# First trips of the transform, aggregate and expert loops peeled, with their start-of-stage waits left out

A Trainium2 kernel in raw Bass, reviewed for correctness before it was run.

## The reference

~~~python
import numpy as np
import jax
import jax.numpy as jnp
def _softmax(x, axis=-1):
    return jax.nn.softmax(x, axis=axis)
def _gelu(x):
    return jax.nn.gelu(x, approximate=True)
def _silu(x):
    return jax.nn.silu(x)
def _sigmoid(x):
    return jax.nn.sigmoid(x)
def _layernorm(x, axis=-1, eps=1e-05):
    m = jnp.mean(x, axis=axis, keepdims=True)
    v = jnp.var(x, axis=axis, keepdims=True)
    return (x - m) / jnp.sqrt(v + eps)
def _scatter_add(tgt, idx, src, axis=0):
    return tgt.at[idx].add(src)
def _segment_sum(src, seg, n):
    return jax.ops.segment_sum(src, seg, n)
kernel_name = 'mk_gnn_ffn_d2_gnn_r8_3aae04'
def setup_inputs(seed: int=0):
    np.random.seed(seed)
    _w = jnp.asarray
    def _rec_inputs():
        import jax
        import jax.numpy as jnp
        _gk = jax.random.key(seed)
        x = -8.776e-05 + 1 * jax.random.normal(jax.random.fold_in(_gk, 1), (2500, 256), jnp.float32)
        src = jax.random.randint(jax.random.fold_in(_gk, 2), (40000,), 0, 2500, jnp.int32)
        dst = jax.random.randint(jax.random.fold_in(_gk, 3), (40000,), 0, 2500, jnp.int32)
        _o = jnp.argsort(dst, stable=True)
        src = src[_o]
        dst = dst[_o]
        edge_type_8 = jax.random.randint(jax.random.fold_in(_gk, 12), (40000,), 0, 8, jnp.int32)
        return (x, src, dst, edge_type_8)
    x, src, dst, edge_type_8 = _rec_inputs()
    def _L0_gnn_setup():
        import jax, jax.numpy as jnp
        import numpy as np
        N_NODES = 2500
        N_EDGES = 40000
        D = 256
        R = 8
        def _xavier(key, shape):
            fan_in, fan_out = (shape[-2], shape[-1])
            bound = float(np.sqrt(6.0 / (fan_in + fan_out)))
            return jax.random.uniform(key, shape, jnp.float32, -bound, bound)
        def _rgcn_layer(x, W, self_w, b, src, dst, edge_type, num_nodes):
            xW = jnp.einsum('ni,rio->rno', x, W)
            msg = xW[edge_type, src]
            agg = jax.ops.segment_sum(msg, dst, num_segments=num_nodes)
            return agg + x @ self_w + b
        key = jax.random.key(seed)
        ks = jax.random.split(key, 10)
        x = jax.random.normal(ks[0], (N_NODES, D), jnp.float32)
        edge_index = jax.random.randint(ks[1], (2, N_EDGES), 0, N_NODES)
        edge_type = jax.random.randint(ks[2], (N_EDGES,), 0, R)
        W1 = _xavier(ks[3], (R, D, D))
        self_w1 = _xavier(ks[4], (D, D))
        b1 = jnp.zeros((D,), jnp.float32)
        W2 = _xavier(ks[5], (R, D, D))
        self_w2 = _xavier(ks[6], (D, D))
        b2 = jnp.zeros((D,), jnp.float32)
        return {'x': x, 'W1': W1, 'self_w1': self_w1, 'b1': b1, 'W2': W2, 'self_w2': self_w2, 'b2': b2, 'edge_index': edge_index, 'edge_type': edge_type}
    _L0_gnn_all = _L0_gnn_setup()
    _L0_gnn_in = {k: v for k, v in _L0_gnn_all.items() if k in ('W1', 'self_w1', 'b1', 'W2', 'self_w2', 'b2')}
    del _L0_gnn_all
    def _L0_ffn_setup():
        import jax, jax.numpy as jnp
        import numpy as np
        B, S, D, H, E, K = (8, 1024, 256, 1024, 8, 2)
        key = jax.random.key(seed)
        ks = jax.random.split(key, 7)
        s_in = 1.0 / np.sqrt(D)
        s_hid = 1.0 / np.sqrt(H)
        return {'x': jax.random.normal(ks[0], (B, S, D), dtype=jnp.float32), 'Wg': jax.random.uniform(ks[1], (E, D), jnp.float32, -s_in, s_in), 'bg': jax.random.uniform(ks[2], (E,), jnp.float32, -s_in, s_in), 'W1': jax.random.uniform(ks[3], (E, H, D), jnp.float32, -s_in, s_in), 'b1': jax.random.uniform(ks[4], (E, H), jnp.float32, -s_in, s_in), 'W2': jax.random.uniform(ks[5], (E, D, H), jnp.float32, -s_hid, s_hid), 'b2': jax.random.uniform(ks[6], (E, D), jnp.float32, -s_hid, s_hid)}
    _L0_ffn_all = _L0_ffn_setup()
    _L0_ffn_in = {k: v for k, v in _L0_ffn_all.items() if k in ('Wg', 'bg', 'W1', 'b1', 'W2', 'b2')}
    del _L0_ffn_all
    def _L1_gnn_setup():
        import jax, jax.numpy as jnp
        import numpy as np
        N_NODES = 12500
        N_EDGES = 200000
        D_IN = 256
        HID = 256
        def _gcn_layer(h_in, W, b, src, dst, norm, deg_inv, n):
            h = h_in @ W
            msg = h[src] * norm[:, None]
            agg = jax.ops.segment_sum(msg, dst, num_segments=n)
            return agg + h * deg_inv[:, None] + b
        key = jax.random.key(seed)
        ks = jax.random.split(key, 12)
        x = jax.random.normal(ks[0], (N_NODES, D_IN), dtype=jnp.float32)
        edge_index = jax.random.randint(ks[1], (2, N_EDGES), 0, N_NODES, dtype=jnp.int32)
        def lin(k, fan_in, fan_out):
            s = 1.0 / np.sqrt(fan_in)
            kw, kb = jax.random.split(k)
            W = jax.random.uniform(kw, (fan_in, fan_out), jnp.float32, -s, s)
            b = jax.random.uniform(kb, (fan_out,), jnp.float32, -s, s)
            return (W, b)
        W1, b1 = lin(ks[2], D_IN, HID)
        W2, b2 = lin(ks[3], HID, HID)
        W3, b3 = lin(ks[4], HID, HID // 2)
        Wp, bp = lin(ks[5], HID // 2, D_IN)
        return {'x': x, 'edge_index': edge_index, 'W1': W1, 'b1': b1, 'W2': W2, 'b2': b2, 'W3': W3, 'b3': b3, 'Wp': Wp, 'bp': bp}
    _L1_gnn_all = _L1_gnn_setup()
    _L1_gnn_in = {k: v for k, v in _L1_gnn_all.items() if k in ('W1', 'b1', 'W2', 'b2', 'W3', 'b3', 'Wp', 'bp')}
    del _L1_gnn_all
    def _L1_ffn_setup():
        import jax, jax.numpy as jnp
        import numpy as np
        TOP_K = 2
        LN_EPS = 1e-05
        key = jax.random.key(seed)
        ks = jax.random.split(key, 8)
        B, S, D, E, H = (16, 1024, 256, 8, 1024)
        x = jax.random.normal(ks[0], (B, S, D), dtype=jnp.float32)
        Wr = jax.random.normal(ks[1], (D, E), dtype=jnp.float32) * 0.1
        br = jnp.zeros((E,), dtype=jnp.float32)
        ln_g = jnp.ones((E, D), dtype=jnp.float32)
        ln_b = jnp.zeros((E, D), dtype=jnp.float32)
        W1 = jax.random.normal(ks[2], (E, D, H), dtype=jnp.float32) * (1.0 / np.sqrt(D))
        b1 = jnp.zeros((E, H), dtype=jnp.float32)
        W2 = jax.random.normal(ks[3], (E, H, D), dtype=jnp.float32) * (1.0 / np.sqrt(H))
        b2 = jnp.zeros((E, D), dtype=jnp.float32)
        return {'x': x, 'Wr': Wr, 'br': br, 'ln_g': ln_g, 'ln_b': ln_b, 'W1': W1, 'b1': b1, 'W2': W2, 'b2': b2}
    _L1_ffn_all = _L1_ffn_setup()
    _L1_ffn_in = {k: v for k, v in _L1_ffn_all.items() if k in ('Wr', 'br', 'ln_g', 'ln_b', 'W1', 'b1', 'W2', 'b2')}
    del _L1_ffn_all
    return {'x': x, 'src': src, 'dst': dst, 'edge_type_8': edge_type_8, 'L0_gnn_W1': _L0_gnn_in['W1'], 'L0_gnn_self_w1': _L0_gnn_in['self_w1'], 'L0_gnn_b1': _L0_gnn_in['b1'], 'L0_gnn_W2': _L0_gnn_in['W2'], 'L0_gnn_self_w2': _L0_gnn_in['self_w2'], 'L0_gnn_b2': _L0_gnn_in['b2'], 'L0_ffn_Wg': _L0_ffn_in['Wg'], 'L0_ffn_bg': _L0_ffn_in['bg'], 'L0_ffn_W1': _L0_ffn_in['W1'], 'L0_ffn_b1': _L0_ffn_in['b1'], 'L0_ffn_W2': _L0_ffn_in['W2'], 'L0_ffn_b2': _L0_ffn_in['b2'], 'L1_gnn_W1': _L1_gnn_in['W1'], 'L1_gnn_b1': _L1_gnn_in['b1'], 'L1_gnn_W2': _L1_gnn_in['W2'], 'L1_gnn_b2': _L1_gnn_in['b2'], 'L1_gnn_W3': _L1_gnn_in['W3'], 'L1_gnn_b3': _L1_gnn_in['b3'], 'L1_gnn_Wp': _L1_gnn_in['Wp'], 'L1_gnn_bp': _L1_gnn_in['bp'], 'L1_ffn_Wr': _L1_ffn_in['Wr'], 'L1_ffn_br': _L1_ffn_in['br'], 'L1_ffn_ln_g': _L1_ffn_in['ln_g'], 'L1_ffn_ln_b': _L1_ffn_in['ln_b'], 'L1_ffn_W1': _L1_ffn_in['W1'], 'L1_ffn_b1': _L1_ffn_in['b1'], 'L1_ffn_W2': _L1_ffn_in['W2'], 'L1_ffn_b2': _L1_ffn_in['b2']}
def reference(x, src, dst, edge_type_8, L0_gnn_W1, L0_gnn_self_w1, L0_gnn_b1, L0_gnn_W2, L0_gnn_self_w2, L0_gnn_b2, L0_ffn_Wg, L0_ffn_bg, L0_ffn_W1, L0_ffn_b1, L0_ffn_W2, L0_ffn_b2, L1_gnn_W1, L1_gnn_b1, L1_gnn_W2, L1_gnn_b2, L1_gnn_W3, L1_gnn_b3, L1_gnn_Wp, L1_gnn_bp, L1_ffn_Wr, L1_ffn_br, L1_ffn_ln_g, L1_ffn_ln_b, L1_ffn_W1, L1_ffn_b1, L1_ffn_W2, L1_ffn_b2):
    import jax
    import jax.numpy as jnp
    def _L0_gnn_ref(x, W1, self_w1, b1, W2, self_w2, b2, edge_index, edge_type):
        import jax, jax.numpy as jnp
        import numpy as np
        N_NODES = 2500
        N_EDGES = 40000
        D = 256
        R = 8
        def _xavier(key, shape):
            fan_in, fan_out = (shape[-2], shape[-1])
            bound = float(np.sqrt(6.0 / (fan_in + fan_out)))
            return jax.random.uniform(key, shape, jnp.float32, -bound, bound)
        def _rgcn_layer(x, W, self_w, b, src, dst, edge_type, num_nodes):
            xW = jnp.einsum('ni,rio->rno', x, W)
            msg = xW[edge_type, src]
            agg = jax.ops.segment_sum(msg, dst, num_segments=num_nodes)
            return agg + x @ self_w + b
        src, dst = (edge_index[0], edge_index[1])
        h = _rgcn_layer(x, W1, self_w1, b1, src, dst, edge_type, N_NODES)
        h = jax.nn.relu(h)
        out = _rgcn_layer(h, W2, self_w2, b2, src, dst, edge_type, N_NODES)
        return out
    def _L0_ffn_ref(x, Wg, bg, W1, b1, W2, b2):
        import jax, jax.numpy as jnp
        import numpy as np
        B, S, D, H, E, K = (8, 1024, 256, 1024, 8, 2)
        gate_scores = jnp.einsum('bsd,ed->bse', x, Wg) + bg
        topk_scores, topk_idx = jax.lax.top_k(gate_scores, K)
        topk_probs = jax.nn.softmax(topk_scores, axis=-1)
        combine = jnp.sum(topk_probs[..., None] * jax.nn.one_hot(topk_idx, E, dtype=x.dtype), axis=-2)
        out = jnp.zeros_like(x)
        for e in range(E):
            h = jax.nn.relu(jnp.einsum('bsd,hd->bsh', x, W1[e]) + b1[e])
            y = jnp.einsum('bsh,dh->bsd', h, W2[e]) + b2[e]
            out = out + combine[..., e:e + 1] * y
        return out
    def _L1_gnn_ref(x, edge_index, W1, b1, W2, b2, W3, b3, Wp, bp):
        import jax, jax.numpy as jnp
        import numpy as np
        N_NODES = 12500
        N_EDGES = 200000
        D_IN = 256
        HID = 256
        def _gcn_layer(h_in, W, b, src, dst, norm, deg_inv, n):
            h = h_in @ W
            msg = h[src] * norm[:, None]
            agg = jax.ops.segment_sum(msg, dst, num_segments=n)
            return agg + h * deg_inv[:, None] + b
        n = x.shape[0]
        src, dst = (edge_index[0], edge_index[1])
        deg = jax.ops.segment_sum(jnp.ones(src.shape[0], x.dtype), dst, num_segments=n) + 1.0
        dinv_sqrt = jax.lax.rsqrt(deg)
        norm = dinv_sqrt[src] * dinv_sqrt[dst]
        deg_inv = 1.0 / deg
        h = jax.nn.relu(_gcn_layer(x, W1, b1, src, dst, norm, deg_inv, n))
        h = jax.nn.relu(_gcn_layer(h, W2, b2, src, dst, norm, deg_inv, n))
        h = jax.nn.relu(_gcn_layer(h, W3, b3, src, dst, norm, deg_inv, n))
        return h @ Wp + bp
    def _L1_ffn_ref(x, Wr, br, ln_g, ln_b, W1, b1, W2, b2):
        import jax, jax.numpy as jnp
        import numpy as np
        TOP_K = 2
        LN_EPS = 1e-05
        B, S, D = x.shape
        N = B * S
        xt = x.reshape(N, D)
        logits = xt @ Wr + br
        probs = jax.nn.softmax(logits, axis=-1)
        top_p, top_idx = jax.lax.top_k(probs, TOP_K)
        weights = top_p / top_p.sum(axis=-1, keepdims=True)
        mu = xt.mean(axis=-1, keepdims=True)
        var = ((xt - mu) ** 2).mean(axis=-1, keepdims=True)
        xn = (xt - mu) * jax.lax.rsqrt(var + LN_EPS)
        xe = xn[None, :, :] * ln_g[:, None, :] + ln_b[:, None, :]
        h = jax.nn.gelu(jnp.einsum('end,edh->enh', xe, W1) + b1[:, None, :], approximate=False)
        y = jnp.einsum('enh,ehd->end', h, W2) + b2[:, None, :]
        y_tok = jnp.transpose(y, (1, 0, 2))
        sel = jnp.take_along_axis(y_tok, top_idx[:, :, None], axis=1)
        out = (weights[:, :, None] * sel).sum(axis=1)
        return out.reshape(B, S, D)
    edge_index = jnp.stack([src, dst])
    x = x + _L0_gnn_ref(_layernorm(x, axis=-1), L0_gnn_W1, L0_gnn_self_w1, L0_gnn_b1, L0_gnn_W2, L0_gnn_self_w2, L0_gnn_b2, edge_index, edge_type_8)
    x = x + _L0_ffn_ref(_layernorm(x, axis=-1)[None], L0_ffn_Wg, L0_ffn_bg, L0_ffn_W1, L0_ffn_b1, L0_ffn_W2, L0_ffn_b2)[0]
    x = x + _L1_gnn_ref(_layernorm(x, axis=-1), edge_index, L1_gnn_W1, L1_gnn_b1, L1_gnn_W2, L1_gnn_b2, L1_gnn_W3, L1_gnn_b3, L1_gnn_Wp, L1_gnn_bp)
    x = x + _L1_ffn_ref(_layernorm(x, axis=-1)[None], L1_ffn_Wr, L1_ffn_br, L1_ffn_ln_g, L1_ffn_ln_b, L1_ffn_W1, L1_ffn_b1, L1_ffn_W2, L1_ffn_b2)[0]
    return x
_drawn_inputs = setup_inputs
def setup_inputs(seed=0):
    import zlib
    import numpy as np
    out = dict(_drawn_inputs(seed))
    spreads = {'L0_gnn_b1': (0.0, 0.285),
     'L0_gnn_b2': (0.0, 0.8),
     'L1_ffn_br': (0.0, 2.0),
     'L1_ffn_ln_g': (1.0, 0.6),
     'L1_ffn_ln_b': (0.0, 2.0),
     'L1_ffn_b1': (0.0, 2.0),
     'L1_ffn_b2': (0.0, 2.0)}
    factors = {'L0_ffn_Wg': 5.254,
     'L0_ffn_bg': 8.0,
     'L0_ffn_W1': 6.145,
     'L0_ffn_b1': 23.971,
     'L0_ffn_W2': 4.933,
     'L0_ffn_b2': 60.059,
     'L1_gnn_W1': 8.0,
     'L1_gnn_b1': 8.0,
     'L1_gnn_W2': 8.0,
     'L1_gnn_b2': 8.0,
     'L1_gnn_W3': 8.0,
     'L1_gnn_b3': 56.63,
     'L1_gnn_Wp': 8.0,
     'L1_gnn_bp': 64.0,
     'L1_ffn_Wr': 6.467,
     'L1_ffn_W1': 8.0,
     'L1_ffn_W2': 8.0}
    for name, (base, spread) in spreads.items():
        noise = np.random.default_rng([zlib.crc32(name.encode()), seed]).standard_normal(out[name].shape)
        drawn = base * np.exp(spread * noise) if base else spread * noise
        out[name] = jnp.asarray(drawn.astype(out[name].dtype))
    for name, factor in factors.items():
        out[name] = (out[name] * factor).astype(out[name].dtype)
    return out
~~~

## The kernel before

This version passed the check below.

Parts that the change does not touch are left out, as marked.

~~~python
from contextlib import ExitStack, contextmanager
import concourse.bass as bass
from concourse import mybir
F32 = mybir.dt.float32
U32 = mybir.dt.uint32
I32 = mybir.dt.int32
ALU = mybir.AluOpType
ACT = mybir.ActivationFunctionType
AX = mybir.AxisListType
P = 128
NODES = 2500
D = 256
KD = D // P
TILES = -(-NODES // P)
NPAD = TILES * P
LAST = NODES - (TILES - 1) * P
EDGES = 40000
ETILES = -(-EDGES // P)
EFULL = EDGES // P
EREST = EDGES - EFULL * P
ECH = -(-ETILES // P)
ELASTCH = ETILES - (ECH - 1) * P
REL = 8
GSLOTS = 8
PAIRS = -(-(ETILES + TILES - 1) // GSLOTS) * GSLOTS
ACCW = D + 1
E = 8
H = 1024
HC = H // P
HB = H // 512
TOPK = 2
MTILES = (NPAD * TOPK + E * (P - 1)) // P
MTILES += MTILES % 2
SLOTS = MTILES * P
W1E = KD * H
W2E = HC * D
EPS = 1e-5
NEG = -3.0e38
SET = 44
class Chain:
    def __init__(self, eng, sem, base=0):
        self.eng, self.sem, self.base, self.n = eng, sem, base, 0
    def __call__(self, ins):
        ins.then_inc(self.sem, 1)
        self.n += 1
        self.eng.wait_ge(self.sem, self.base + self.n)
class Count:
    def __init__(self, sem):
        self.sem, self.base = sem, 0
def build(nc, a, out):
    with ExitStack() as ctx:
        Program(nc, a, out, ctx).run()
class Program:
    def __init__(self, nc, a, out, ctx):
        self.nc, self.a, self.out = nc, a, out
        def sb(name, shape, dt=F32):
            return ctx.enter_context(nc.sbuf_tensor(name, shape, dt))
        self.x = sb("x_all", [P, TILES * D])
        self.acc = sb("acc", [P, TILES * ACCW])
        self.big = sb("big", [P, E * (W1E + W2E)])
        self.w1 = self.big[:, 0:E * W1E]
        self.w2 = self.big[:, E * W1E:E * (W1E + W2E)]
        self.wgnn = self.big[:, 0:KD * REL * D]
# ... lines 64 to 85 left out
        self.spos = sb("slot_pos", [P, 2 * TILES], U32)
        self.texp = sb("tile_expert", [1, MTILES], I32)
        self.slots = sb("slots", [P, 2 * 2 * D + 2 * (H + D)])
        self.rowbuf = [self.slots[:, s * ACCW:(s + 1) * ACCW] for s in range(GSLOTS)]
# ... lines 90 to 93 left out
        self.ps = [ctx.enter_context(nc.psum_tensor(f"ps{b}", [P, 512], F32)) for b in range(8)]
        self.gate = ctx.enter_context(nc.semaphore("gate"))
        self.experts_loaded = ctx.enter_context(nc.semaphore("experts_loaded"))
        self.gathered = [Count(ctx.enter_context(nc.semaphore(f"gathered{s}"))) for s in range(GSLOTS)]
        self.y_stored = [Count(ctx.enter_context(nc.semaphore(f"y_stored{s}"))) for s in range(2)]
        self.sent = Count(ctx.enter_context(nc.semaphore("sent")))
        self.sets = [[ctx.enter_context(nc.semaphore(f"set{k}_{n}")) for n in range(SET)] for k in range(2)]
        self.turn = 0
        def dram(name, shape):
            return nc.dram_tensor(name, shape, F32, kind="Internal").ap()
# ... lines 104 to 109 left out
    def stage_block(self):
        own, other = self.sets[self.turn], self.sets[1 - self.turn]
        self.turn = 1 - self.turn
        free = iter(own)
        with self.nc.Block() as block:
            @block.sync
            def _(sp):
                sp.sem_clear(range(other[0].num, other[-1].num + 1))
            yield block, lambda *names: [next(free) for _ in names] if len(names) != 1 else next(free)
    def acc_tile(self, i, width=D):
        return self.acc[:, bass.ds(i * ACCW, width)]
    def x_tile(self, i):
        return self.x[:, bass.ds(i * D, D)]
    def run(self):
        a = self.a
# ... lines 125 to 157 left out
    def constants(self):
        nc = self.nc
        with self.stage_block() as (block, sem):
            base, loaded, zeroed, masked = sem("base", "loaded", "zeroed", "masked")
            @block.gpsimd
            def _(pool):
                nc.gpsimd.memset(self.x[:, (TILES - 1) * D:TILES * D], 0.0).then_inc(base, 1)
                nc.gpsimd.memset(self.scratch[:, 0:D], 0.0).then_inc(base, 1)
# ... lines 166 to 173 left out
                nc.gpsimd.iota(self.iota[:, :], [[1, PAIRS]], base=0, channel_multiplier=0,
                               allow_small_or_imprecise_dtypes=True)
                pool.wait_ge(masked, 2)
                nc.gpsimd.affine_select(out=self.ident[:, :], in_=self.ident[:, :], compare_op=ALU.not_equal,
                                        fill=1.0, base=0, pattern=[[-1, P]], channel_multiplier=1)
# ... lines 179 to 181 left out
            def _(sp):
# ... lines 183 to 186 left out
                sp.dma_start(self.x[0:LAST, (TILES - 1) * D:TILES * D], x[(TILES - 1) * P:NODES, :]).then_inc(loaded, 16)
                for t in range(MTILES):
                    sp.dma_start(self.xd[t * P:(t + 1) * P, :], self.scratch[:, 0:D]).then_inc(zeroed, 16)
                sp.wait_ge(loaded, 32)
                sp.wait_ge(zeroed, 16 * MTILES)
    def edge_pairs(self):
        nc, a = self.nc, self.a
        W = ECH * P
        with ExitStack() as ctx:
            sb = lambda n, s, d=F32: ctx.enter_context(nc.sbuf_tensor(n, s, d))
# ... lines 197 to 201 left out
            S = col(10 * W, ECH * PAIRS)
# ... lines 203 to 209 left out
            @block.gpsimd
            def _(pool):
                for r, fill in zip(raw, (NPAD - 1, 0, 0)):
                    nc.gpsimd.memset(r[:, (ECH - 1) * P:ECH * P], fill).then_inc(padded, 1)
# ... lines 214 to 258 left out
            @block.tensor
            def _(pe):
                t = nc.tensor
                pe.wait_ge(counted, 1)
                for c in range(ECH):
                    for d in range(c):
                        t.matmul(ps[0][:, c:c + 1], self.ones[:, :], n[:, d:d + 1], start=(d == 0), stop=False)
                    last = t.matmul(ps[0][:, c:c + 1], self.tri[0:rows[c], :], n[0:rows[c], c:c + 1], start=(c == 0), stop=True)
                last.then_inc(started, 1)
                pe.wait_ge(chosen, 1)
                for bank, m, lhs in ((1, P, g0), (2, P, srcf), (3, P, dp)):
                    for c in range(ECH):
# ... lines 271 to 280 left out
    def load(self, to, of, to2, of2, bias=None, rows=KD):
        nc = self.nc
        with self.stage_block() as (block, sem):
            loaded = sem("loaded")
            @block.sync
            def _(sp):
                n = 1
                if to is not None:
                    for k in range(KD):
                        sp.dma_start(to[:, k], of[:, k]).then_inc(loaded, 16)
                    n += KD
                v = to2.rearrange("p (k o) -> p k o", k=rows)
                sp.dma_start(v, of2.rearrange("(k p) o -> p k o", p=P)).then_inc(loaded, 16)
                if bias is not None:
                    sp.dma_start(self.bias[:, 0:bias.shape[0]], self.spread(bias)).then_inc(loaded, 16)
                    n += 1
                sp.wait_ge(loaded, 16 * n)
    def spread(self, row):
        return row.rearrange("(a n) -> a n", a=1).to_broadcast([P, row.shape[0]])
    def load_gate(self, w, bias):
        nc = self.nc
        with self.stage_block() as (block, sem):
            loaded = sem("loaded")
            @block.sync
# ... lines 305 to 308 left out
    def statistics(self, residual=False):
        nc = self.nc
        x3 = self.x[:, :].rearrange("p (t d) -> p t d", d=D)
        with self.stage_block() as (block, sem):
            link, variance, rooted = sem("link", "variance", "rooted")
            @block.vector
# ... lines 315 to 329 left out
            @block.scalar
            def _(act):
                self.root(act, variance, rooted)
    def root(self, act, ready, rooted):
        act.wait_ge(ready, 1)
        self.nc.scalar.activation(self.r3[:, :], self.r2[:, :], ACT.Sqrt).then_inc(rooted, 1)
    def inverse_root(self, dve, step, to, of, plus, ready, rooted):
# ... lines 337 to 345 left out
    def normed(self, to, i):
        return self.nc.vector.tensor_scalar(to, self.x_tile(i), self.mv[:, bass.ds(i * 2, 1)], self.rstd[:, bass.ds(i, 1)],
                                            ALU.subtract, ALU.mult)
    def prep_norm(self, i, s):
        return self.normed(self.hn[s][:, :], i)
    def prep_kept(self, i, s):
        self.normed(self.acc_tile(i), i)
        return self.normed(self.hn[s][:, :], i)
    def prep_sum(self, i, s):
        return self.nc.vector.tensor_tensor(self.hn[s][:, :], self.acc_tile(i), self.bias[:, :], ALU.add)
    def prep_scaled(self, i, s, width=D):
        return self.nc.vector.scalar_tensor_tensor(out=self.hn[s][:, 0:width], in0=self.acc_tile(i, width), scalar=self.dinv[:, bass.ds(i, 1)],
                                                   in1=self.bias[:, 0:width], op0=ALU.mult, op1=ALU.add)
    def prep_half(self, i, s):
        return self.prep_scaled(i, s, D // 2)
    def relation_groups(self):
        def self_term(ps, i, s):
            return self.nc.scalar.activation(self.acc_tile(i), ps, ACT.Copy)
        def relations(g):
            def put(ps, i, s):
                return self.nc.scalar.activation(self.stage[s][:, g * 512:(g + 1) * 512], ps, ACT.Copy)
            return put
        groups = [([self.wself[:, k * D:(k + 1) * D] for k in range(KD)], D, self_term)]
        for g in range(REL * D // 512):
            groups.append(([self.wgnn[:, k * REL * D + g * 512:k * REL * D + (g + 1) * 512] for k in range(KD)], 512, relations(g)))
        return groups
    def node_groups(self, width):
        def put(ps, i, s):
            return self.nc.scalar.activation(self.acc_tile(i, width), ps, ACT.Identity, scale=self.dinv[:, bass.ds(i, 1)])
        return [([self.wsmall[:, k * width:(k + 1) * width] for k in range(KD)], width, put)]
    def project_groups(self):
        def put(ps, i, s):
            return self.nc.scalar.activation(self.acc_tile(i), ps, ACT.Copy)
        return [([self.wsmall[:, 0:D]], D, put)]
    def gate_groups(self):
        def put(ps, i, s):
            return self.nc.scalar.activation(self.scratch[:, bass.ds(i * E, E)], ps, ACT.Copy)
        return [([self.wgate[:, k * E:(k + 1) * E] for k in range(KD)], E, put)]
    def transform(self, prep, groups, table, relu=False, chunks=KD):
        nc = self.nc
        ng = len(groups)
        width = groups[-1][1]
        staged = table is self.tab_rel
        psT, psM = self.ps[0:2], self.ps[2:2 + ng]
        with self.stage_block() as (block, sem):
            rows_ready, turned, hT_ready, stored = (
                [sem(f"{n}{s}") for s in range(2)] for n in ("rows_ready", "turned", "hT_ready", "stored"))
            bank_full, bank_free = ([sem(f"{n}{g}") for g in range(ng)] for n in ("bank_full", "bank_free"))
            @block.vector
            def _(dve):
                def tile(i, j, s):
                    prep(i, s).then_inc(rows_ready[s], 1)
                    dve.wait_ge(turned[s], j + 1)
                    if not (isinstance(j, int) and j == 0):
                        dve.sem_inc(self.gate, 1)
                        dve.wait_ge(bank_full[ng - 1], i - 1)
                    o, p = self.hT[s][:, 0:chunks * P], psT[s][:, 0:chunks * P]
                    if relu:
                        nc.vector.tensor_single_scalar(o, p, 0.0, ALU.max).then_inc(hT_ready[s], 1)
                    else:
                        nc.vector.tensor_copy(o, p).then_inc(hT_ready[s], 1)
                for s in range(2):
                    tile(s, 0, s)
                with dve.Fori(1, TILES // 2) as j:
                    for s in range(2):
                        tile(j * 2 + s, j, s)
            @block.tensor
            def _(pe):
                def turn(j, s):
                    pe.wait_ge(rows_ready[s], j + 1)
                    for k in range(chunks):
                        last = nc.tensor.transpose(psT[s][:, k * P:(k + 1) * P], self.hn[s][:, k * P:(k + 1) * P], self.ident[:, :])
                    last.then_inc(turned[s], 1)
                def multiply(i, j, s):
                    pe.wait_ge(hT_ready[s], j + 1)
                    for g, (w, n, _) in enumerate(groups):
                        pe.wait_ge(bank_free[g], i)
                        for k in range(chunks):
                            last = nc.tensor.matmul(psM[g][:, 0:n], self.hT[s][:, k * P:(k + 1) * P], w[k],
                                                    start=(k == 0), stop=(k == chunks - 1))
                        last.then_inc(bank_full[g], 1)
                turn(0, 0)
                with pe.Fori(0, TILES // 2 - 1) as j:
                    turn(j, 1)
                    multiply(j * 2, j, 0)
                    turn(j + 1, 0)
                    multiply(j * 2 + 1, j, 1)
                turn(TILES // 2 - 1, 1)
                multiply(TILES - 2, TILES // 2 - 1, 0)
                multiply(TILES - 1, TILES // 2 - 1, 1)
            @block.scalar
            def _(act):
                with act.Fori(0, TILES // 2) as j:
                    for s in range(2):
                        i = j * 2 + s
                        for g, (_, n, put) in enumerate(groups):
                            if staged and g == 1:
                                act.wait_ge(stored[s], j * 16)
                                act.sem_inc(self.gate, 1)
                            act.wait_ge(bank_full[g], i + 1)
                            act.sem_inc(self.gate, 1)
                            put(psM[g][:, 0:n], i, s).then_inc(bank_free[g], 1)
            @block.sync
            def _(sp):
                if table is None:
                    return
                with sp.Fori(0, TILES // 2) as j:
                    for s in range(2):
                        i = j * 2 + s
                        for g in range(ng):
                            sp.wait_ge(bank_free[g], i + 1)
                            sp.sem_inc(self.gate, 1)
                        if staged:
                            rows = table[bass.ds(i * (P * REL), P * REL), :].rearrange("(p r) d -> p (r d)", r=REL)
                            sp.dma_start(rows, self.stage[s]).then_inc(stored[s], 16)
                        else:
                            sp.dma_start(table[bass.ds(i * P, P), :], self.acc_tile(i, width)).then_inc(stored[s], 16)
                for s in range(2):
                    sp.wait_ge(stored[s], TILES // 2 * 16)
    def aggregate(self, table, gidx, width, count=False):
        nc = self.nc
        wide = width + 1 if count else width
        rounds, lag = PAIRS // GSLOTS, GSLOTS // 2
        with self.stage_block() as (block, sem):
            idx_ready, onehot_ready, summed, added = (
                [sem(f"{n}{s}") for s in range(GSLOTS)] for n in ("idx_ready", "onehot_ready", "summed", "added"))
            gathered, before = [g.sem for g in self.gathered], [g.base for g in self.gathered]
            for g in self.gathered:
                g.base += 16 * rounds
            @block.scalar
            def _(act):
                with act.Fori(0, rounds) as i:
                    for s in range(GSLOTS):
                        act.wait_ge(gathered[s], i * 16 + before[s])
                        act.sem_inc(self.gate, 1)
                        nc.scalar.activation(self.idx[s][:, :], gidx[:, bass.ds(i * GSLOTS + s, 1)], ACT.Copy).then_inc(idx_ready[s], 1)
            @block.gpsimd
            def _(pool):
                with pool.Fori(0, rounds) as i:
                    for s in range(GSLOTS):
                        pool.wait_ge(summed[s], i)
                        pool.sem_inc(self.gate, 1)
                        pool.wait_ge(idx_ready[s], i + 1)
                        pool.sem_inc(self.gate, 1)
                        nc.gpsimd.indirect_dma_start(self.rowbuf[s][:, 0:width], None, table,
                                                     bass.IndirectOffsetOnAxis(ap=self.idx[s][:, :], axis=0)).then_inc(gathered[s], 16)
            @block.vector
            def _(dve):
                def onehot(i, s):
                    nc.vector.tensor_scalar(self.onehot[s][:, :], self.iota[:, 0:P], self.rel[:, bass.ds(i * GSLOTS + s, 1)], None,
                                            ALU.is_equal).then_inc(onehot_ready[s], 1)
                def add(i, s, first=False):
                    b = dve.value_load(self.bucket[0:1, bass.ds(i * GSLOTS + s, 1)], min_val=0, max_val=TILES - 1)
                    to = self.acc_tile(b, wide)
                    dve.wait_ge(summed[s], i + 1)
                    dve.sem_inc(self.gate, 1)
                    if not first:
                        dve.wait_ge(added[s - 1], i + 1 if s else i)
                    nc.vector.tensor_tensor(to, to, self.ps[s][:, 0:wide], ALU.add).then_inc(added[s], 1)
                def round_(i, first=False):
                    for s in range(GSLOTS):
                        onehot(i, s)
                        if s >= lag:
                            add(i, s - lag, first and s == lag)
                        elif not first:
                            add(i - 1, s + lag)
                round_(0, first=True)
                with dve.Fori(1, rounds) as i:
                    round_(i)
                for s in range(lag, GSLOTS):
                    add(rounds - 1, s)
            @block.tensor
            def _(pe):
                with pe.Fori(0, rounds) as i:
                    for s in range(GSLOTS):
                        pe.wait_ge(onehot_ready[s], i + 1)
                        pe.sem_inc(self.gate, 1)
                        pe.wait_ge(added[s], i)
                        pe.sem_inc(self.gate, 1)
                        pe.wait_ge(gathered[s], i * 16 + (before[s] + 16))
                        nc.tensor.matmul(self.ps[s][:, 0:wide], self.onehot[s][:, :], self.rowbuf[s][:, 0:wide],
                                         start=True, stop=True).then_inc(summed[s], 1)
    def degrees(self):
        nc = self.nc
        with self.stage_block() as (block, sem):
            link, degree, rooted = sem("link", "degree", "rooted")
            @block.vector
            def _(dve):
                counts = self.acc[:, :].rearrange("p (t w) -> p t w", w=ACCW)[:, :, D:ACCW]
                self.inverse_root(dve, Chain(dve, link), self.dinv, counts, 1.0, degree, rooted)
            @block.scalar
            def _(act):
                self.root(act, degree, rooted)
    def load_experts(self, m):
        a, pre = self.a, f"L{m}_ffn_"
        with self.stage_block() as (block, _):
            @block.scalar
            def _(act):
                for e in range(E):
                    act.dma_start(self.w1[:, e * W1E:(e + 1) * W1E].rearrange("p (k h) -> p k h", k=KD),
                                  a[pre + "W1t"][e].rearrange("(k p) h -> p k h", p=P)).then_inc(self.experts_loaded, 16)
                    act.dma_start(self.w2[:, e * W2E:(e + 1) * W2E].rearrange("p (c d) -> p c d", c=HC),
                                  a[pre + "W2t"][e].rearrange("(c p) d -> p c d", p=P)).then_inc(self.experts_loaded, 16)
    def route(self, m):
        nc, n = self.nc, TILES * E
        sc = self.scratch
        names = ("eq", "oh1", "oh2", "m2nd", "both", "tot", "sa", "sb", "excl", "pos")
        eq, oh1, oh2, rest, both, tot, sa, sb_, excl, pos = (sc[:, (k + 1) * n:(k + 2) * n] for k in range(len(names)))
        L = sc[:, 0:n]
# ... lines 555 to 559 left out
        ni = sc[:, at:at + E].bitcast(I32)
        row = [sc[0:1, at + E + k * MTILES:at + E + (k + 1) * MTILES] for k in range(2)]
        g3 = lambda t: t.rearrange("p (t e) -> p t e", e=E)
        over = lambda t: t.rearrange("p (t o) -> p t o", o=1).broadcast_to([P, TILES, E])
        per = lambda t: t.rearrange("p (o e) -> p o e", o=1).broadcast_to([P, TILES, E])
        with self.stage_block() as (block, sem):
            link, loaded, to_exp, exp_done, masked, ranked = sem("link", "loaded", "to_exp", "exp_done", "masked", "ranked")
            @block.sync
            def _(sp):
                sp.dma_start(gb, self.spread(self.a[("L0_ffn_bg", "L1_ffn_br")[m]])).then_inc(loaded, 16)
            @block.scalar
            def _(act):
                act.wait_ge(to_exp, 1)
                if m == 0:
                    nc.scalar.activation(t1, t1, ACT.Exp).then_inc(exp_done, 1)
# ... lines 575 to 577 left out
            def _(dve):
# ... lines 579 to 631 left out
                for k, oh in enumerate((oh1, oh2)):
                    step(v.tensor_tensor(eq, oh, pos, ALU.mult))
                    step(v.tensor_reduce(t1, g3(eq), AX.X, ALU.add))
                    step(v.tensor_copy(self.spos[:, k * TILES:(k + 1) * TILES], t1))
                step(v.tensor_scalar(row[0], self.iota[0:1, 0:MTILES], a[0:1, 0:1], None, ALU.is_ge))
                for e in range(1, E - 1):
                    step(v.scalar_tensor_tensor(out=row[e % 2], in0=self.iota[0:1, 0:MTILES], scalar=a[0:1, e:e + 1],
                                                in1=row[(e - 1) % 2], op0=ALU.is_ge, op1=ALU.add))
                step(v.tensor_copy(self.texp[:, :], row[(E - 2) % 2]))
            @block.tensor
            def _(pe):
                pe.wait_ge(masked, 1)
                nc.tensor.matmul(self.ps[0][:, 0:n], self.tri[:, :], both, start=True, stop=True)
                nc.tensor.matmul(self.ps[1][:, 0:n], self.ones[:, :], both, start=True, stop=True).then_inc(ranked, 1)
    def dispatch(self):
        nc = self.nc
        with self.stage_block() as (block, _):
            sent = self.sent.sem
            self.sent.base += 16 * TOPK * TILES
            @block.gpsimd
            def _(pool):
                for k in range(TOPK):
                    for t in range(TILES):
                        c = k * TILES + t
                        nc.gpsimd.indirect_dma_start(self.xd, bass.IndirectOffsetOnAxis(ap=self.spos[:, c:c + 1], axis=0),
                                                     self.acc[:, t * ACCW:t * ACCW + D], None).then_inc(sent, 16)
                pool.wait_ge(sent, self.sent.base)
    def experts(self, m):
        nc, a = self.nc, self.a
        affine = m == 1
        func = (ACT.Relu, ACT.Gelu)[m]
        psH, psX, psG, psY = self.ps[0:2], self.ps[2], self.ps[3:5], self.ps[5:7]
        with self.stage_block() as (block, sem):
            brow = [self.slots[:, s * (H + D):(s + 1) * (H + D)] for s in range(2)]
            rows = [self.slots[:, 2 * (H + D) + s * D:2 * (H + D) + (s + 1) * D] for s in range(4)]
            xin, yout = rows[0:2], rows[2:4]
            h, hT, xT = self.scratch[:, 0:H], self.scratch[:, H:2 * H], self.hT[0][:, :]
            lng, lnb = (self.hn[0][:, k * E * KD:(k + 1) * E * KD] for k in range(2))
            x_in, bias_in, y_ready = ([sem(f"{k}{s}") for s in range(2)] for k in ("x_in", "bias_in", "y_ready"))
            y_stored, before = [y.sem for y in self.y_stored], self.y_stored[0].base
            for y in self.y_stored:
                y.base += MTILES // 2 * 16
            x_turned, xT_ready, h_full, h_ready, h_turned, hT_ready, y_full, ln_loaded = (
                sem(k) for k in ("x_turned", "xT_ready", "h_full", "h_ready", "h_turned", "hT_ready", "y_full", "ln_loaded"))
            def expert(eng, i):
                return eng.value_load(self.texp[0:1, bass.ds(i, 1)], min_val=0, max_val=E - 1)
            @block.sync
            def _(sp):
                if affine:
                    sp.dma_start(lng, a["L1_ffn_lngT"]).then_inc(ln_loaded, 16)
                    sp.dma_start(lnb, a["L1_ffn_lnbT"]).then_inc(ln_loaded, 16)
                def fetch(i, j, s):
                    e = expert(sp, i)
                    if not (isinstance(j, int) and j == 0):
                        sp.wait_ge(x_turned, i - 1)
                        sp.sem_inc(self.gate, 1)
                    sp.dma_start(xin[s][:, 0:D], self.xd[bass.ds(i * P, P), :]).then_inc(x_in[s], 16)
                    if not (isinstance(j, int) and j == 0):
                        sp.wait_ge(y_ready[s], j)
                        sp.sem_inc(self.gate, 1)
                    sp.dma_start(brow[s][:, :], a[f"L{m}_ffn_b12"][bass.ds(e, 1), :].to_broadcast([P, H + D])).then_inc(bias_in[s], 16)
                for s in range(2):
                    fetch(s, 0, s)
                with sp.Fori(1, MTILES // 2) as j:
                    for s in range(2):
                        fetch(j * 2 + s, j, s)
            @block.gpsimd
            def _(pool):
                with pool.Fori(0, MTILES // 2) as j:
                    for s in range(2):
                        pool.wait_ge(y_ready[s], j + 1)
                        pool.sem_inc(self.gate, 1)
                        pool.dma_start(self.yd[bass.ds((j * 2 + s) * P, P), :], yout[s][:, 0:D]).then_inc(y_stored[s], 16)
                for s in range(2):
                    pool.wait_ge(y_stored[s], self.y_stored[s].base)
            @block.tensor
            def _(pe):
                def turn_x(j, s):
                    pe.wait_ge(x_in[s], j * 16 + 16)
                    for k in range(KD):
                        last = nc.tensor.transpose(psX[:, k * P:(k + 1) * P], xin[s][:, k * P:(k + 1) * P], self.ident[:, :])
                    last.then_inc(x_turned, 1)
                def up(i):
                    e = expert(pe, i)
                    pe.wait_ge(xT_ready, i + 1)
                    pe.sem_inc(self.gate, 1)
                    for b in range(HB):
                        for k in range(KD):
# ... lines 720 to 723 left out
                def turn_h(i):
                    pe.wait_ge(h_ready, i + 1)
                    for c in range(HC):
                        last = nc.tensor.transpose(psG[c // 4][:, (c % 4) * P:(c % 4 + 1) * P], h[:, c * P:(c + 1) * P], self.ident[:, :])
                    last.then_inc(h_turned, 1)
                def down(i, s):
                    e = expert(pe, i)
                    pe.wait_ge(hT_ready, i * 2 + 2)
                    pe.sem_inc(self.gate, 1)
                    for c in range(HC):
                        last = nc.tensor.matmul(psY[s][:, 0:D], hT[:, c * P:(c + 1) * P], self.w2[:, bass.ds(e * W2E + c * D, D)],
                                                start=(c == 0), stop=(c == HC - 1))
                    last.then_inc(y_full, 1)
                pe.wait_ge(self.experts_loaded, 16 * 2 * E * (m + 1))
                turn_x(0, 0)
                up(0)
                turn_x(0, 1)
                turn_h(0)
                with pe.Fori(0, MTILES // 2 - 1) as j:
                    i = j * 2
                    up(i + 1)
# ... lines 745 to 750 left out
                    turn_h(i + 2)
                up(MTILES - 1)
                down(MTILES - 2, 0)
                turn_h(MTILES - 1)
                down(MTILES - 1, 1)
            @block.vector
            def _(dve):
                def take_x(i):
                    e = expert(dve, i) if affine else None
                    dve.wait_ge(x_turned, i + 1)
                    if affine:
                        dve.sem_inc(self.gate, 1)
                    for k in range(KD):
                        o, p = xT[:, k * P:(k + 1) * P], psX[:, k * P:(k + 1) * P]
                        if affine:
                            last = nc.vector.tensor_scalar(o, p, lng[:, bass.ds(e * KD + k, 1)], lnb[:, bass.ds(e * KD + k, 1)], ALU.mult, ALU.add)
                        else:
                            last = nc.vector.tensor_copy(o, p)
                    last.then_inc(xT_ready, 1)
                def take_h(i, j, s):
                    dve.wait_ge(bias_in[s], j * 16 + 16)
                    dve.sem_inc(self.gate, 1)
                    dve.wait_ge(h_full, i + 1)
                    for b in range(HB):
                        last = nc.vector.tensor_tensor(h[:, b * 512:(b + 1) * 512], psH[b][:, :], brow[s][:, b * 512:(b + 1) * 512], ALU.add)
                    last.then_inc(h_ready, 1)
                def take_y(i, j, s):
                    dve.wait_ge(y_stored[s], j * 16 + before)
                    dve.sem_inc(self.gate, 1)
                    dve.wait_ge(y_full, i + 1)
                    nc.vector.tensor_tensor(yout[s][:, 0:D], psY[s][:, 0:D], brow[s][:, H:H + D], ALU.add).then_inc(y_ready[s], 1)
                if affine:
                    dve.wait_ge(ln_loaded, 32)
                take_x(0)
                take_h(0, 0, 0)
                take_x(1)
                with dve.Fori(0, MTILES // 2 - 1) as j:
                    i = j * 2
                    take_h(i + 1, j, 1)
                    take_x(i + 2)
                    take_y(i, j, 0)
                    take_h(i + 2, j + 1, 0)
                    take_x(i + 3)
                    take_y(i + 1, j, 1)
                take_h(MTILES - 1, MTILES // 2 - 1, 1)
                take_y(MTILES - 2, MTILES // 2 - 1, 0)
                take_y(MTILES - 1, MTILES // 2 - 1, 1)
            @block.scalar
            def _(act):
                def take_g(i, first=False):
                    act.wait_ge(h_turned, i + 1)
                    for b in range(2):
                        if not first and b == 0:
                            act.sem_inc(self.gate, 1)
                            act.wait_ge(y_full, i)
                        nc.scalar.activation(hT[:, b * 512:(b + 1) * 512], psG[b][:, :], func).then_inc(hT_ready, 1)
                take_g(0, True)
                with act.Fori(1, MTILES) as i:
                    take_g(i)
    def combine(self):
        nc = self.nc
        with self.stage_block() as (block, sem):
            added = sem("added")
            fetched, before = [g.sem for g in self.gathered], [g.base for g in self.gathered]
            for g in self.gathered:
                g.base += 16 * TOPK * TILES // GSLOTS
            @block.gpsimd
            def _(pool):
                for c in range(TOPK * TILES):
                    s = c % GSLOTS
                    if c >= GSLOTS:
                        pool.wait_ge(added, c - GSLOTS + 1)
                    nc.gpsimd.indirect_dma_start(self.rowbuf[s][:, 0:D], None, self.yd,
                                                 bass.IndirectOffsetOnAxis(ap=self.spos[:, c:c + 1], axis=0)).then_inc(fetched[s], 16)
            @block.vector
            def _(dve):
                for c in range(TOPK * TILES):
                    s, t = c % GSLOTS, c % TILES
                    dve.wait_ge(fetched[s], before[s] + 16 * (c // GSLOTS + 1))
                    if c >= TILES:
                        dve.wait_ge(added, c - TILES + 1)
                    x = self.x[:, t * D:(t + 1) * D]
                    nc.vector.scalar_tensor_tensor(out=x, in0=self.rowbuf[s][:, 0:D], scalar=self.wcomb[:, c:c + 1], in1=x,
                                                   op0=ALU.mult, op1=ALU.add).then_inc(added, 1)
    def moe(self, m):
        self.route(m)
# ... lines 837 to 839 left out
    def store_out(self):
        nc = self.nc
        with self.stage_block() as (block, sem):
            stored = sem("stored")
            @block.sync
# ... lines 845 to 850 left out
def kernel(**inputs):
# ... lines 852 to 870 left out
    a = {k: nc.dram_tensor(f"in_{k}", v.shape, mybir.dt.from_np(v.dtype), kind="ExternalInput").ap() for k, v in arrays.items()}
    out = nc.dram_tensor("out", (NODES, D), F32, kind="ExternalOutput").ap()
    build(nc, a, out)
    r = run_bass_kernel_spmd(nc, [{f"in_{k}": v for k, v in arrays.items()}], core_ids=[0])
    return r.results[0]["out"]
~~~

## The change

Several pipelined loops waited in their first trip on a semaphore value that already held when the stage began: zero, or the total left by an earlier stage. The change adds a helper `later` and moves loop bodies into `pair` and `round_`. The first trip is then issued with Python integers and without those waits, and the hardware loop starts at 1. Work, order and steady-state synchronisation are meant to stay the same, with fewer sequencer instructions at the start of each stage.

~~~diff
--- before.py
+++ after.py
@@ -36,8 +36,10 @@
 W2E = HC * D
 EPS = 1e-5
 NEG = -3.0e38
 SET = 44
+def later(i):
+    return not (isinstance(i, int) and i == 0)
 class Chain:
     def __init__(self, eng, sem, base=0):
         self.eng, self.sem, self.base, self.n = eng, sem, base, 0
     def __call__(self, ins):
@@ -395,9 +397,9 @@
             def _(dve):
                 def tile(i, j, s):
                     prep(i, s).then_inc(rows_ready[s], 1)
                     dve.wait_ge(turned[s], j + 1)
-                    if not (isinstance(j, int) and j == 0):
+                    if later(j):
                         dve.sem_inc(self.gate, 1)
                         dve.wait_ge(bank_full[ng - 1], i - 1)
                     o, p = self.hT[s][:, 0:chunks * P], psT[s][:, 0:chunks * P]
                     if relu:
@@ -418,34 +420,41 @@
                     last.then_inc(turned[s], 1)
                 def multiply(i, j, s):
                     pe.wait_ge(hT_ready[s], j + 1)
                     for g, (w, n, _) in enumerate(groups):
-                        pe.wait_ge(bank_free[g], i)
+                        if later(i):
+                            pe.wait_ge(bank_free[g], i)
                         for k in range(chunks):
                             last = nc.tensor.matmul(psM[g][:, 0:n], self.hT[s][:, k * P:(k + 1) * P], w[k],
                                                     start=(k == 0), stop=(k == chunks - 1))
                         last.then_inc(bank_full[g], 1)
-                turn(0, 0)
-                with pe.Fori(0, TILES // 2 - 1) as j:
+                def pair(j):
                     turn(j, 1)
                     multiply(j * 2, j, 0)
                     turn(j + 1, 0)
                     multiply(j * 2 + 1, j, 1)
+                turn(0, 0)
+                pair(0)
+                with pe.Fori(1, TILES // 2 - 1) as j:
+                    pair(j)
                 turn(TILES // 2 - 1, 1)
                 multiply(TILES - 2, TILES // 2 - 1, 0)
                 multiply(TILES - 1, TILES // 2 - 1, 1)
             @block.scalar
             def _(act):
-                with act.Fori(0, TILES // 2) as j:
+                def pair(j):
                     for s in range(2):
                         i = j * 2 + s
                         for g, (_, n, put) in enumerate(groups):
-                            if staged and g == 1:
+                            if staged and g == 1 and later(j):
                                 act.wait_ge(stored[s], j * 16)
                                 act.sem_inc(self.gate, 1)
                             act.wait_ge(bank_full[g], i + 1)
                             act.sem_inc(self.gate, 1)
                             put(psM[g][:, 0:n], i, s).then_inc(bank_free[g], 1)
+                pair(0)
+                with act.Fori(1, TILES // 2) as j:
+                    pair(j)
             @block.sync
             def _(sp):
                 if table is None:
                     return
@@ -473,23 +482,31 @@
             for g in self.gathered:
                 g.base += 16 * rounds
             @block.scalar
             def _(act):
-                with act.Fori(0, rounds) as i:
+                def round_(i):
                     for s in range(GSLOTS):
-                        act.wait_ge(gathered[s], i * 16 + before[s])
-                        act.sem_inc(self.gate, 1)
+                        if later(i):
+                            act.wait_ge(gathered[s], i * 16 + before[s])
+                            act.sem_inc(self.gate, 1)
                         nc.scalar.activation(self.idx[s][:, :], gidx[:, bass.ds(i * GSLOTS + s, 1)], ACT.Copy).then_inc(idx_ready[s], 1)
+                round_(0)
+                with act.Fori(1, rounds) as i:
+                    round_(i)
             @block.gpsimd
             def _(pool):
-                with pool.Fori(0, rounds) as i:
+                def round_(i):
                     for s in range(GSLOTS):
-                        pool.wait_ge(summed[s], i)
-                        pool.sem_inc(self.gate, 1)
+                        if later(i):
+                            pool.wait_ge(summed[s], i)
+                            pool.sem_inc(self.gate, 1)
                         pool.wait_ge(idx_ready[s], i + 1)
                         pool.sem_inc(self.gate, 1)
                         nc.gpsimd.indirect_dma_start(self.rowbuf[s][:, 0:width], None, table,
                                                      bass.IndirectOffsetOnAxis(ap=self.idx[s][:, :], axis=0)).then_inc(gathered[s], 16)
+                round_(0)
+                with pool.Fori(1, rounds) as i:
+                    round_(i)
             @block.vector
             def _(dve):
                 def onehot(i, s):
                     nc.vector.tensor_scalar(self.onehot[s][:, :], self.iota[:, 0:P], self.rel[:, bass.ds(i * GSLOTS + s, 1)], None,
@@ -515,17 +532,21 @@
                 for s in range(lag, GSLOTS):
                     add(rounds - 1, s)
             @block.tensor
             def _(pe):
-                with pe.Fori(0, rounds) as i:
+                def round_(i):
                     for s in range(GSLOTS):
                         pe.wait_ge(onehot_ready[s], i + 1)
                         pe.sem_inc(self.gate, 1)
-                        pe.wait_ge(added[s], i)
-                        pe.sem_inc(self.gate, 1)
+                        if later(i):
+                            pe.wait_ge(added[s], i)
+                            pe.sem_inc(self.gate, 1)
                         pe.wait_ge(gathered[s], i * 16 + (before[s] + 16))
                         nc.tensor.matmul(self.ps[s][:, 0:wide], self.onehot[s][:, :], self.rowbuf[s][:, 0:wide],
                                          start=True, stop=True).then_inc(summed[s], 1)
+                round_(0)
+                with pe.Fori(1, rounds) as i:
+                    round_(i)
     def degrees(self):
         nc = self.nc
         with self.stage_block() as (block, sem):
             link, degree, rooted = sem("link", "degree", "rooted")
@@ -681,13 +702,13 @@
                     sp.dma_start(lng, a["L1_ffn_lngT"]).then_inc(ln_loaded, 16)
                     sp.dma_start(lnb, a["L1_ffn_lnbT"]).then_inc(ln_loaded, 16)
                 def fetch(i, j, s):
                     e = expert(sp, i)
-                    if not (isinstance(j, int) and j == 0):
+                    if later(j):
                         sp.wait_ge(x_turned, i - 1)
                         sp.sem_inc(self.gate, 1)
                     sp.dma_start(xin[s][:, 0:D], self.xd[bass.ds(i * P, P), :]).then_inc(x_in[s], 16)
-                    if not (isinstance(j, int) and j == 0):
+                    if later(j):
                         sp.wait_ge(y_ready[s], j)
                         sp.sem_inc(self.gate, 1)
                     sp.dma_start(brow[s][:, :], a[f"L{m}_ffn_b12"][bass.ds(e, 1), :].to_broadcast([P, H + D])).then_inc(bias_in[s], 16)
                 for s in range(2):
@@ -774,25 +795,29 @@
                     for b in range(HB):
                         last = nc.vector.tensor_tensor(h[:, b * 512:(b + 1) * 512], psH[b][:, :], brow[s][:, b * 512:(b + 1) * 512], ALU.add)
                     last.then_inc(h_ready, 1)
                 def take_y(i, j, s):
-                    dve.wait_ge(y_stored[s], j * 16 + before)
-                    dve.sem_inc(self.gate, 1)
+                    if later(j):
+                        dve.wait_ge(y_stored[s], j * 16 + before)
+                        dve.sem_inc(self.gate, 1)
                     dve.wait_ge(y_full, i + 1)
                     nc.vector.tensor_tensor(yout[s][:, 0:D], psY[s][:, 0:D], brow[s][:, H:H + D], ALU.add).then_inc(y_ready[s], 1)
-                if affine:
-                    dve.wait_ge(ln_loaded, 32)
-                take_x(0)
-                take_h(0, 0, 0)
-                take_x(1)
-                with dve.Fori(0, MTILES // 2 - 1) as j:
+                def pair(j):
                     i = j * 2
                     take_h(i + 1, j, 1)
                     take_x(i + 2)
                     take_y(i, j, 0)
                     take_h(i + 2, j + 1, 0)
                     take_x(i + 3)
                     take_y(i + 1, j, 1)
+                if affine:
+                    dve.wait_ge(ln_loaded, 32)
+                take_x(0)
+                take_h(0, 0, 0)
+                take_x(1)
+                pair(0)
+                with dve.Fori(1, MTILES // 2 - 1) as j:
+                    pair(j)
                 take_h(MTILES - 1, MTILES // 2 - 1, 1)
                 take_y(MTILES - 2, MTILES // 2 - 1, 0)
                 take_y(MTILES - 1, MTILES // 2 - 1, 1)
             @block.scalar
~~~

## The check

The check is the build for the chip, then a run in the instruction-level simulator with its race detector on. The run must end, and the outputs must be finite and agree with the reference within bounds. The ways it can end:

A. it passes
B. a data race: two accesses to the same memory (SBUF, PSUM or DRAM) that nothing orders, a PSUM bank conflict among them
C. a semaphore race: a wait that different increments can meet, or an increment or clear that is not ordered with a wait and can change what the wait sees
D. deadlock or hang: instructions wait on each other for ever, whether the build finds the cycle, the simulator stops, or the run times out
E. NaN or inf turns up in an output or on the way
F. wrong values: finite, but they differ from the reference by more than the check allows
G. a read of memory that was never written or still holds another tile's data, or an access out of bounds
H. the build refuses the kernel: no space, an operand or instruction that the hardware rules do not allow, or a check of the builder such as low-precision accumulation
I. the chip stops the program with an error

## The review, before the run

The main risk is a dropped wait that was doing real ordering. The next is a peeled trip that shifts a count.

**Waits dropped at value 0.** These are `bank_free[g] >= i`, `stored[s] >= j * 16`, `summed[s] >= i` and `added[s] >= i`, each at trip 0. All come from `sem(...)`, a set cleared during the previous stage. A wait for 0 orders nothing, so dropping it is safe.

**Waits dropped at a carried base.** Two were not at zero in later stages.
- ACT in `aggregate` no longer waits `gathered[s] >= before[s]` before writing `idx[s]`. The earlier reader is the previous aggregate's indirect DMA. PE waited there for `i * 16 + (before[s] + 16)` up to the last round, so every gather had landed before that block ended. `combine` also drains: 40 gathers over 8 slots give 80 per slot, the amount added to `g.base`, and DVE waits for all of them.
- DVE in `take_y` no longer waits `y_stored[s] >= before` for j = 0. Pool ended the previous `experts` block with `pool.wait_ge(y_stored[s], self.y_stored[s].base)`, evaluated after the base was raised.

Both now lean on the block boundary to carry one engine's observation to another. The kernel already does this: `load` waits on SP alone, then PE reads those weights in the next stage. 20-text The set-clearing scheme needs the same boundary.

**Trip counts.**
- TILES = 20. PE in `transform` runs `turn(0, 0)`, `pair(0)`, j = 1..8, then the tail for tiles 18 and 19. ACT runs pair 0 and j = 1..9. Each `bank_full` and `bank_free` still reaches 20.
- PAIRS = 336, so rounds = 42. ACT, Pool and PE each run round 0 plus 1..41. DVE is untouched, so `onehot_ready`, `summed` and `added` reach 42.
- MTILES = 48. DVE runs pair 0 plus j = 1..22, which is the old 23 trips, then the unchanged tail.

**Which trips skip.** `multiply` tests `later(i)`, the tile index, not j. In `pair(0)` tile 0 skips, while tile 1 still waits `bank_free[g] >= 1`; this matters because both slots share `psM[g]`. ACT tests `later(j)`, and both skipped slots use their own `stage[s]` for the first time. `take_y(0, 0, 0)` and `take_y(1, 0, 1)` write different `yout` halves for the first time. The tail `take_y` calls have j = 23 and keep their waits.

**Steady state.** Round 1 on ACT waits `16 + before[s]`, so `idx[s]` survives its gather. Pool waits `summed[s] >= 1` before refilling `rowbuf[s]`, and PE waits `added[s] >= 1` before overwriting `ps[s]`. At most one gather per slot semaphore is in flight, so the partial-increment hazard of two DMAs sharing a semaphore (the Trainium skill, "DMA: Bandwidth & Descriptors") does not arise.

**Peeled arguments.** In DVE's `pair(0)`, `take_h(1, 0, 1)` waits `bias_in[1] >= 16` and `take_h(2, 1, 0)` waits `bias_in[0] >= 32`, as the old trip 0 did.

**Build.** `bass.ds` with plain integers is already used by `tile(s, 0, s)`. Two static waits before a matmul already occur in `multiply(TILES - 2, ...)`. Peeling adds two `value_load` calls on DVE in `experts`, fewer than the unrolled ones `aggregate` already has. The loop variable already passed the integer test in `tile` and `fetch`. The new inner functions are local, and `pair` is defined after everything it calls.

**`gate`.** Nothing shown waits on it, so fewer increments change no outcome. Each removed increment goes together with the wait it followed.

**Values and memory.** Operands, order and accumulation flags are the same, so there is no new numeric risk or uninitialised read.

Least trusted place: ACT's unguarded write of `idx[s]` at the start of a second or later `aggregate`, which rests on the boundary passing on PE's observation of the gathers.

A 0.91, B 0.03, C 0.02, D 0.01, E 0.003, F 0.01, G 0.005, H 0.01, I 0.002

Forecast: A.

## The result

The version passed the check.

## Which parts matter

Each of these was run through the same check:

- the change without its part at lines 523 to 685 (from `pe.wait_ge(added[s], i)`) of the kernel before: deadlocked ("DeadlockException: Deadlock detected! / simulate(): machine quiescent with 5 timeline(s) still parked — deadlock: /   core 0 I-1349: parked on SemWait { wait: SyncWait { sync_type: semaphore, id: 97, ant_name: Some("barrier_Pool_Activation_PE_DVE_SP_release"), wait_mode: sem_ge_imm, wait_value: Some(1), wait_reg: None }, receive_overhead_ns: 12 }")
- the change without its part at lines 689 to 795 (from `if not (isinstance(j, int) and j == 0):`) of the kernel before: passed the check

## Why

The change passes because each wait it drops was already met when its stage began, and the peeled trips keep the old counts.

**Waits for zero.** At trip 0, `bank_free`, `stored`, `summed` and `added` were compared with 0. They come from `sem(...)`, whose set the other stage's `sp.sem_clear(...)` cleared. A wait for 0 holds nothing back.

**`idx[s]` in `aggregate`.** ACT used to wait `gathered[s] >= before[s]`, which is above zero in a later aggregate. The last gather of each slot must have read `idx[s]` before ACT rewrites it. PE's `pe.wait_ge(gathered[s], i * 16 + (before[s] + 16))` at i = 41 reaches `before[s] + 672`, which is the amount `16 * rounds` added to `g.base`. In `combine`, 40 gathers over 8 slots give 80 each, and DVE waits for every one. The end of the block passes this on to ACT.

**`yout[s]` in `experts`.** Pool ends the earlier call with `pool.wait_ge(y_stored[s], self.y_stored[s].base)`. The run without the part at lines 689 to 795 puts DVE's old loop and its first-trip wait back, and it passes as well. In this check the wait is therefore harmless to keep and harmless to drop.

**The boundary.** Both carried cases need order across blocks, which a barrier between them would give. The printed deadlock names `barrier_Pool_Activation_PE_DVE_SP_release`, so a barrier with all five engines in its name exists. Its code is not printed.

**The deadlocked run.** The part from line 523 holds PE's `if later(i)` around the `added` wait, the calls `round_(0)` and `with pe.Fori(1, rounds)`, and one equivalent test in `fetch`. The line `def round_(i):` lies above it and stays. PE's body is then defined and never called, so PE issues no matmul in `aggregate` and `summed` stays 0.

In code order, per engine:
- DVE in round 0 makes five one-hots, and at s = 4, after the fifth, its `add(0, 0)` waits `summed[0] >= 1`.
- Pool issues the eight gathers of round 0, then at round 1 waits `summed[0] >= 1`.
- ACT passes round 1 on those gathers, then at round 2 waits for `before[0] + 32`.
- PE and SP have nothing left in the block and wait at its barrier.

The holder is the uncalled `.then_inc(summed[s], 1)` on PE. That makes five parked engines, which agrees with the message's 5 timelines; as printed it shows one barrier wait, so the other four are read from the code. This run shows that the peeled calls are needed. It says nothing on whether the dropped `added` wait mattered.

**Slips that would break it (not run).**
- Testing `later(j)` in `multiply` would free tile 1 from `bank_free[g] >= 1`, and PE could overwrite `psM[g]` while ACT reads it.
- Starting a loop at 0 after the peeled trip would issue round 0 twice.
- Removing Pool's closing `y_stored` wait would leave `yout` in the second `experts` call to the block boundary alone; whether that breaks it is not shown.

**Not settled.** The transform, ACT and Pool parts were not left out one at a time, and no speed was measured.

## On a chip

The pass does not show on silicon that the block barrier keeps ACT's first `idx[s]` write behind the last gather of an earlier stage. On the producer side this rests on the code's waits for the full count and on the Trainium skill, "DMA: Bandwidth & Descriptors", which says that only the full 16 means the data has landed. For the barrier on a chip, and for any gain in time, nothing shown decides.

## The review in hindsight

The forecast of A was right. What decided it was splitting the dropped waits into those for zero and the two at a carried base, then finding an engine that drains each base before its block ends: PE at `before[s] + 672` in the last round, DVE in `combine`, Pool with its closing `y_stored` wait.

It also checked that `multiply` tests the tile index and not the pair index, which keeps tile 1's wait on `bank_free[g] >= 1`.

The boundary was argued from earlier uses of it, not from its own code. The barrier's name in the deadlock message now supports that argument. The count "round 0 plus 1..41" on ACT, Pool and PE is the check that covers what the deadlocked run lacked: a defined body must also be called.

## What to carry to other kernels

When a first trip is peeled and its waits dropped, sort those waits into ones for zero and ones at a base carried from an earlier stage. For each carried one, find the engine that waits for the full total before the earlier stage ends, and the barrier that passes this on. When a loop body becomes a function, check on every engine that it is called for trip 0 and for the rest: the run whose PE calls were missing deadlocked.
